# A change to a kernel

A Trainium2 kernel in Tile for eight cores. Each change is traced through the code before it is run; then its result is given, and at the end why.

## The inputs

From the reference program:

~~~python
kernel_name = 'mk_adj_resnorm_d1_adj_r2_ab6410'
_drawn_inputs = setup_float32
def setup_float32(seed: int=0):
    np.random.seed(seed)
    _w = jnp.asarray
    def _rec_inputs():
        import jax
        import jax.numpy as jnp
        _gk = jax.random.key(0)
        x = 7.22e-05 + 1 * jax.random.normal(jax.random.fold_in(_gk, 1), (8, 2048, 128), jnp.float32)
        _a = jax.random.bernoulli(jax.random.fold_in(_gk, 2), 0.0078125, (2048, 2048))
        _a = jnp.logical_or(_a, jnp.swapaxes(_a, -1, -2))
        _a = jnp.logical_or(_a, jnp.eye(2048, dtype=bool))
        _af = _a.astype(jnp.float32)
        _af = _af * jax.random.uniform(jax.random.fold_in(_gk, 3), (2048, 2048), jnp.float32, 0.05, 0.119748)
        adj = _af
        return (x, adj)
    x, adj = _rec_inputs()
    def _L0_gnn_setup():
        import jax, jax.numpy as jnp
        import numpy as np
        B, N, F_IN, F_OUT = (8, 2048, 128, 128)
        key = jax.random.key(0)
        k1, k2, k3 = jax.random.split(key, 3)
        H = jax.random.normal(k1, (B, N, F_IN), dtype=jnp.float32)
        W = jax.random.normal(k2, (F_IN, F_OUT), dtype=jnp.float32) * (1.0 / np.sqrt(F_IN))
        A = jax.random.normal(k3, (N, N), dtype=jnp.float32) * (1.414 * np.sqrt(2.0 / (N + N)))
        return {'H': H, 'W': W, 'A': A}
    _L0_gnn_all = _L0_gnn_setup()
    _L0_gnn_in = {k: v for k, v in _L0_gnn_all.items() if k in ('W',)}
    del _L0_gnn_all
    return {'x': x, 'adj': adj, 'L0_gnn_W': _L0_gnn_in['W']}
def setup_float32(seed=0):
    import zlib
    import numpy as np
    out = dict(_drawn_inputs(seed))
    spreads = {}
    factors = {}
    for name, (base, spread) in spreads.items():
        noise = np.random.default_rng([zlib.crc32(name.encode()), seed]).standard_normal(out[name].shape)
        drawn = base * np.exp(spread * noise) if base else spread * noise
        out[name] = jnp.asarray(drawn.astype(out[name].dtype))
    for name, factor in factors.items():
        out[name] = (out[name] * factor).astype(out[name].dtype)
    return out
def setup_inputs():
    return {k: jnp.asarray(v).astype(jnp.bfloat16) for k, v in setup_float32(0).items()}
~~~

## The kernel

This version passes the check below.

~~~python
import concourse.bass as bass
from concourse import mybir
from concourse.libnrt import PhysicalAddress
from concourse.masks import make_identity
from concourse.replica_groups import get_dma_mask_from_physical, logical_to_physical_core_id
BF = mybir.dt.bfloat16
F32 = mybir.dt.float32
ALU = mybir.AluOpType
ACTF = mybir.ActivationFunctionType
AXX = mybir.AxisListType.X
ENG = mybir.EngineType
XORDER = [0, 7, 1, 6, 2, 5, 4, 3]
HALVED = [7, 6, 5, 4, 3]
ORDERED = {ENG.PE, ENG.Activation, ENG.DVE, ENG.Pool}
B, N, F = 8, 2048, 128
R = 8
ROWS = N // R
EPS = 1e-5
TINY = 1.5e-35
def input_shard_spec():
    return {}
def kernel(tc, ins, outs):
    nc = tc.nc
    x, adj, w = ins["x"], ins["adj"], ins["L0_gnn_W"]
    out = outs[0]
    pid_v = nc.vector.partition_id()
    with (
        tc.sbuf_pool(name="const", bufs=1) as const,
        tc.sbuf_pool(name="work", bufs=3) as work,
        tc.psum_pool(name="psum", bufs=5) as psum,
        tc.psum_pool(name="psumz", bufs=2) as psumz,
        tc.psum_pool(name="psum1", bufs=1) as psum1,
    ):
        with tc.manual_schedule(engines=ORDERED):
            arow = [None] + [const.tile([128, 2, 256], BF, name=f"arow{d}") for d in range(1, 5)]
            acol = [const.tile([128, 2, 256], BF, name=f"acol{d}") for d in range(5)]
            srx = {d: const.tile([128, 2, 256], BF, name=f"srx{d}") for d in range(5, 8)}
            xb = {
                b: const.tile([128, 8, 256], BF, name=f"xb{b}") for b in XORDER
            }
            w_sb = const.tile([128, 128], BF, name="w_sb")
            mine = const.tile([128, 5, 2], F32, name="mine")
            def x_pieces(b, k):
                cuts = {0, 8, 8 - k if k else 4}
                if b == 0:
                    cuts |= {4, 6} | ({2} if k == 4 or k == 0 else set()) if k >= 4 or k == 0 else {2, 4}
                if b in (7, 6, 5):
                    cuts |= {3} if k in (0, 1, 2, 3, 4) else {6 if k == 5 else 4}
                cuts = sorted(cuts)
                return [(lo, hi, (k + lo) % 8) for lo, hi in zip(cuts[:-1], cuts[1:])]
            def x_load(b, k, lo, hi, j):
                xv = x[b].rearrange("(j p t) f -> p j (t f)", t=2, p=128)
                nc.sync.dma_start(out=xb[b][:, lo:hi, :], in_=xv[:, j : j + hi - lo, :])
            ident = const.tile([128, 128], BF, name="ident")
            make_identity(nc, ident[:])
            for arm in tc.SwitchCoreId([ENG.SP, ENG.Pool], n=128):
                k = arm.logical % 8
                own = slice(k * ROWS, (k + 1) * ROWS)
                def load_row(d):
                    j = (k + d) % 8
                    nc.sync.dma_start(
                        out=arow[d][:],
                        in_=adj[own, j * ROWS : (j + 1) * ROWS].rearrange("(h q) m -> q h m", h=2),
                    )
                def load_col(d, eng):
                    j = (k + d) % 8
                    eng.dma_start(
                        out=acol[d][:],
                        in_=adj[j * ROWS : (j + 1) * ROWS, own].rearrange("(p t) n -> p t n", t=2),
                    )
                for d in (2, 3, 4):
                    load_col(d, nc.gpsimd)
                load_col(0, nc.sync)
                load_row(1)
                load_col(1, nc.sync)
                for d in (2, 3, 4):
                    load_row(d)
                for piece in x_pieces(0, k)[:2]:
                    x_load(0, k, *piece)
            yall = {b: const.tile([128, R, 2, 128], BF, name=f"yall{b}") for b in range(B) if b not in HALVED}
            yrecv = {(b, h): const.tile([64, R, 256], BF, name=f"yrecv{b}{h}") for b in HALVED for h in range(2)}
            dext = const.tile([128, 16, 5, 2], F32, name="dext")
            with tc.collective(
                replica_groups=[list(range(8))], shared_outs=[dext[:]] + [t[:] for t in srx.values()] + [t[:] for t in [*yall.values(), *yrecv.values()]],
                sems=5 + 13
            ) as cc:
                dsem, *ysem = cc.sems
                rsem = {d: ysem.pop() for d in (5, 6, 7)}
                lsem = ysem.pop()
                wz = const.tile([128, 512], BF, name="wz")
                nc.vector.memset(wz[:], 0.0)
                ident32 = const.tile([128, 128], F32, name="ident32")
                nc.vector.tensor_copy(ident32[:], ident[:])
                ones = const.tile([128, 1], BF, name="ones")
                nc.vector.memset(ones[:], 1.0)
                warm = const.tile([128, 1], F32, name="warm")
                nc.vector.memset(warm[:], 1.0)
                nc.scalar.activation(warm[:], warm[:], ACTF.Sqrt)
                dyn = const.tile([128, 8], F32, name="dyn")
                nc.vector.memset(dyn[:, bass.ds(pid_v, 1)], 1.0)
                zwarm = psumz.tile([128, 512], F32, name="z")
                for _ in range(5):
                    nc.tensor.matmul(zwarm[:], lhsT=wz[:, 0:128], rhs=wz[:], start=True, stop=True)
                sraw = [const.tile([128, 2, 256], BF, name=f"sraw{d}") for d in range(5)]
                dps = psum1.tile([128, 2], F32, name="dps")
                def s_tile(dst, d, t, first=True):
                    for s in range(2):
                        if d == 0:
                            blk, o = acol[0][:, s, :], dst.rearrange("p (q s) -> p s q", s=2)[:, s, :]
                        else:
                            blk, o = arow[d][:, s, :], dst[:, s * 128 : (s + 1) * 128]
                        nc.tensor.matmul(
                            o,
                            lhsT=blk.rearrange("q (p t) -> q t p", t=2)[:, t, :],
                            rhs=ident[:],
                            start=(first and s == 0),
                            stop=False,
                            skip_group_check=True,
                        )
                    nc.tensor.matmul(
                        dst,
                        lhsT=ident[:],
                        rhs=acol[d][:, t, :],
                        start=False,
                        stop=True,
                        skip_group_check=True,
                    )
                def relu(d, t, sps):
                    part = mine[:, 4 - d, t : t + 1] if d else None
                    if t == (d == 4):
                        nc.scalar.activation(sraw[d][:, t, :], sps, ACTF.Relu, accum_out=part)
                    elif part is None:
                        nc.vector.tensor_scalar(sraw[d][:, t, :], sps, 0.0, None, op0=ALU.max)
                    else:
                        nc.vector.tensor_scalar(sraw[d][:, t, :], sps, 0.0, 0.0, op0=ALU.max, op1=ALU.add, accum_out=part)
                def row_sums(d, t):
                    for s in range(2):
                        nc.tensor.matmul(
                            dps[:, s : s + 1],
                            lhsT=sraw[d][:, t, :].rearrange("p (q s) -> p s q", s=2)[:, s, :],
                            rhs=ones[:],
                            start=(d == 0 and t == 0 and s == 0),
                            stop=(d == 3 and t == 1),
                            skip_group_check=True,
                        )
                def send_blocks():
                    for arm in tc.SwitchCoreId([ENG.Pool], n=128):
                        rank = arm.logical % 8
                        base = arm.logical - rank
                        phys = [logical_to_physical_core_id(base + r, arm.node_id_4) for r in range(8)]
                        for e in (1, 2, 3):
                            to = phys[(rank + e) % 8]
                            dst = PhysicalAddress.from_phys(to, node_id=arm.node_id_4)
                            cc.remote_dma(
                                srx[8 - e][:].rearrange("p t n -> p (t n)"),
                                sraw[e][:].rearrange("p t n -> p (t n)"),
                                remote_sem=rsem[8 - e],
                                local_sem=lsem,
                                pid=dst.pnc,
                                routing_id=dst.rid,
                                dma_engine_mask=get_dma_mask_from_physical(phys[rank], to),
                            )
                todo = []
                for d, t in [(d, t) for d in range(5) for t in range(2)]:
                    sps = psum.tile([128, 512], F32, name="ps")
                    s_tile(sps[:, 0:256], d, t)
                    relu(d, t, sps[:, 0:256])
                    if d < 4:
                        todo.append((d, t))
                    if (d, t) == (1, 1):
                        nc.vector.tensor_copy(xb[0][:, 7, 0:2], sraw[1][:, 1, 0:2])
                    if (d, t) == (3, 1):
                        nc.vector.tensor_copy(xb[0][:, 4, 0:2], sraw[2][:, 1, 0:2])
                        send_blocks()
                    if len(todo) > 3:
                        row_sums(*todo.pop(0))
                while todo:
                    row_sums(*todo.pop(0))
                nc.vector.tensor_scalar(mine[:, 4, :], dps[:, 0:2], TINY, None, op0=ALU.max)
                inc = sum(
                    cc.remote_dma_broadcast_einops(
                        dext[:, c : c + 8].rearrange("p r e s -> p r (e s)"),
                        mine[:].rearrange("p e s -> p (e s)"),
                        remote_sem=dsem,
                        repeat="R p f -> S p R f",
                    )
                    for c in (0, 8)
                )
                for arm in tc.SwitchCoreId([ENG.SP], n=128):
                    k = arm.logical % 8
                    for piece in x_pieces(0, k)[:1:-1]:
                        x_load(0, k, *piece)
                    for piece in x_pieces(7, k):
                        x_load(7, k, *piece)
                    nc.sync.dma_start(out=w_sb[:], in_=w[:, :])
                    for piece in x_pieces(XORDER[2], k):
                        x_load(XORDER[2], k, *piece)
                    for b in XORDER[3:7]:
                        for piece in x_pieces(b, k):
                            x_load(b, k, *piece)
                late_s = {}
                for arm in tc.SwitchCoreId([ENG.Pool], n=128):
                    rank = arm.logical % 8
                    base = arm.logical - rank
                    phys = [logical_to_physical_core_id(base + r, arm.node_id_4) for r in range(8)]
                    for e in (1, 2, 3):
                        mask = get_dma_mask_from_physical(phys[(rank - e) % 8], phys[rank])
                        cc.wait_inc(rsem[8 - e], bin(mask).count("1"), acquire=[srx[8 - e][:]])
                    masks = [get_dma_mask_from_physical(phys[rank], phys[(rank + e) % 8]) for e in (1, 2, 3)]
                    cc.wait_inc(
                        lsem, sum(bin(v).count("1") for v in masks), acquire_for_writing=[sraw[e][:] for e in (1, 2, 3)]
                    )
                spair = [psum.tile([128, 512], F32, name="ps") for _ in range(3)]
                def late_tiles(d):
                    for t in range(2):
                        late_s[d, t] = spair[d - 5][:, t * 256 : (t + 1) * 256]
                        for s in range(2):
                            nc.tensor.matmul(
                                late_s[d, t].rearrange("p (q s) -> p s q", s=2)[:, s, :],
                                lhsT=srx[d][:, s, :].rearrange("q (p t) -> q t p", t=2)[:, t, :],
                                rhs=ident[:],
                                start=(t == 0 and s == 0),
                                stop=(t == 1 and s == 1),
                                skip_group_check=True,
                            )
                late_tiles(7)
                late_tiles(6)
                for _ in range(2):
                    nc.tensor.matmul(zwarm[:], lhsT=wz[:, 0:128], rhs=wz[:], start=True, stop=True)
                cc.wait_inc(dsem, inc, acquire=[dext[:]])
                dall = const.tile([128, 8, 2], F32, name="dall")
                win = dext[:].rearrange("p i e s -> p (i e s)")[:, 40:160]
                gath = bass.AP(win.tensor, win.offset, [list(win.ap[0]), [10, 8], [1, 2], [12, 5]])
                nc.vector.tensor_reduce(dall[:], gath, axis=AXX, op=ALU.add)
                dflat = dall[:].rearrange("p d s -> p (d s)")
                crot = const.tile([128, 16], F32, name="crot")
                dsq = const.tile([128, 2, 16], F32, name="dsq")
                nc.scalar.activation(
                    dsq[:], bass.AP(dflat.tensor, dflat.offset, [list(dflat.ap[0]), [0, 2], [1, 16]]), ACTF.Sqrt
                )
                def inverse(lo, hi):
                    src = dsq[:].rearrange("p c d -> p (c d)")[:, bass.ds(pid_v * 2 + lo, hi - lo)]
                    nc.vector.reciprocal(crot[:, lo:hi], src)
                sp = [const.tile([128, 2, 256], BF, name=f"sp{d}") for d in range(8)]
                epsdh = const.tile([128, 2], F32, name="epsdh")
                dinv = const.tile([128, 2], F32, name="dinv")
                ndinv = const.tile([128, 2], F32, name="ndinv")
                dsafe = const.tile([128, 2], F32, name="dsafe")
                epsd = const.tile([128, 2], F32, name="epsd")
                down = dflat[:, bass.ds(pid_v * 2, 2)]
                nc.vector.scalar_tensor_tensor(dsafe[:], down, TINY, down, op0=ALU.is_le, op1=ALU.add)
                inverse(2, 4)
                inverse(4, 16)
                for _ in range(2):
                    nc.tensor.matmul(zwarm[:, 0:16], lhsT=ident32[:], rhs=dflat, start=True, stop=True)
                late_tiles(5)
                wneg = const.tile([128, 128], BF, name="wneg")
                ORDER = [(d % 8, t) for d in range(1, 9) for t in range(2)]
                class Unit:
                    def __init__(self, b, half=None):
                        self.b, self.half, self.full = b, half, half is None
                        self.split = half == 0 and b in (7, 6, 5)
                        self.n = 2 if self.full else 1
                        self.pool, self.tag = (work, "") if self.full else (const, f"{b}{half}")
                        self.lo, self.hi = (0, 128) if self.full else (half * 64, half * 64 + 64)
                    def scaled_x(self, on_pool=False):
                        self.xd = self.pool.tile([128, self.n, 128], F32, name=f"xd{self.tag}")
                        for s in range(2):
                            o = self.xd[:, s, :] if self.full else self.xd[s * 64 : (s + 1) * 64, 0, :]
                            xo = xb[self.b][self.lo : self.hi, 0, s * 128 : (s + 1) * 128]
                            c = dinv[self.lo : self.hi, s : s + 1]
                            if on_pool:
                                nc.gpsimd.tensor_scalar(o, xo, c, None, op0=ALU.mult)
                            else:
                                nc.scalar.activation(o, xo, ACTF.Copy, scale=c)
                    def start(self):
                        self.z = (psumz if self.full else psum).tile([128, 512], F32, name="z" if self.full else "ps")
                    def main(self, order):
                        for d, t in order:
                            nc.tensor.matmul(
                                self.z[:, 0 : 128 * self.n],
                                lhsT=xb[self.b][:, d, t * 128 : (t + 1) * 128],
                                rhs=sp[d][:, t, 2 * self.lo : 2 * self.hi],
                                start=((d, t) == ORDER[0]),
                                stop=((d, t) == ORDER[-1]),
                            )
                    def copy_z(self):
                        self.zt = self.pool.tile([128, 128 * self.n], BF, name=f"zt{self.tag}")
                        nc.scalar.copy(
                            self.zt[:].rearrange("f (s q) -> f q s", s=2),
                            self.z[:, 0 : 128 * self.n].rearrange("f (q s) -> f q s", s=2),
                        )
                    def project(self):
                        self.ops = psum.tile([128, 512], F32, name="ps")
                        for s in range(self.n):
                            nc.tensor.matmul(
                                self.ops[:, s * 128 : (s + 1) * 128],
                                lhsT=self.zt[:, s * 128 : (s + 1) * 128],
                                rhs=wneg[:],
                                start=(s == 0),
                                stop=True,
                                skip_group_check=True,
                            )
                    def residual(self):
                        self.h = self.pool.tile([128, self.n, 128], BF, name=f"h{self.tag}")
                        nc.vector.scalar_tensor_tensor(
                            self.h[:].rearrange("p s o -> p (s o)"),
                            self.ops[:, 0 : 128 * self.n],
                            0.0,
                            self.xd[:].rearrange("p s o -> p (s o)"),
                            op0=ALU.max,
                            op1=ALU.add,
                        )
                    def stats(self, between=lambda: None):
                        st = self.pool.tile([128, 2, 6], F32, name=f"st{self.tag}")
                        self.mv = self.pool.tile([128, 2, 2], F32, name=f"mv{self.tag}")
                        for s in range(self.n):
                            nc.vector.bn_stats(st[:, s, :], self.h[:, s, :])
                        between()
                        for s in range(self.n):
                            nc.vector.bn_aggr(self.mv[:, s, :], st[:, s, :])
                    def deviation(self):
                        self.rstd = self.pool.tile([128, 2], F32, name=f"rstd{self.tag}")
                        eps = epsd[:] if self.full else epsdh[:, self.half : self.half + 1]
                        for s in range(self.n):
                            nc.scalar.activation(
                                self.rstd[:, s : s + 1], self.mv[:, s, 1:2], ACTF.Sqrt, bias=eps[:, s : s + 1]
                            )
                    def reciprocal(self):
                        nc.vector.reciprocal(self.rstd[:, 0 : self.n], self.rstd[:, 0 : self.n])
                    def normalise(self, s=0):
                        rows, c = slice(0, 128), s
                        if self.full:
                            o = yall[self.b][:, 0, s, :]
                        elif self.split:
                            rows, c = slice(s * 64, (s + 1) * 64), 0
                            o = yrecv[self.b, self.half][:, 0, s * 128 : (s + 1) * 128]
                        else:
                            self.y = const.tile([128, 128], BF, name=f"y{self.tag}")
                            o = self.y[:]
                        nc.vector.tensor_scalar(
                            o,
                            self.h[rows, c, :],
                            self.mv[rows, c, 0:1],
                            self.rstd[rows, c : c + 1],
                            op0=ALU.subtract,
                            op1=ALU.mult,
                        )
                    def keep_own(self):
                        for s in range(2):
                            nc.scalar.copy(
                                yrecv[self.b, self.half][:, 0, s * 128 : (s + 1) * 128],
                                self.y[s * 64 : (s + 1) * 64, :],
                            )
                full = [Unit(b) for b in XORDER if b not in HALVED]
                early = [Unit(7, 0), Unit(6, 0), Unit(5, 0), Unit(4, 0), Unit(4, 1)]
                late = [Unit(3, 0), Unit(3, 1), Unit(5, 1), Unit(6, 1), Unit(7, 1)]
                on_act = {(2, 1), (4, 0), (5, 0), (5, 1), (7, 0), (7, 1)}
                for d, t in ORDER:
                    c = crot[:, 2 * d + t : 2 * d + t + 1]
                    if d >= 5:
                        if (d, t) in on_act:
                            nc.scalar.activation(sp[d][:, t, :], late_s[d, t], ACTF.Copy, scale=c)
                        else:
                            nc.vector.tensor_scalar(sp[d][:, t, :], late_s[d, t], c, None, op0=ALU.mult)
                    elif d == 0:
                        nc.gpsimd.tensor_scalar(sp[d][:, t, :], sraw[d][:, t, :], c, None, op0=ALU.mult)
                    elif (d, t) in on_act:
                        nc.scalar.activation(sp[d][:, t, :], sraw[d][:, t, :], ACTF.Copy, scale=c)
                    else:
                        nc.vector.tensor_scalar(sp[d][:, t, :], sraw[d][:, t, :], c, None, op0=ALU.mult)
                    if (d, t) == (2, 0):
                        inverse(0, 2)
                    if (d, t) == (4, 1):
                        nc.scalar.activation(dinv[:], dsafe[:], ACTF.Sqrt)
                    if (d, t) == (6, 1):
                        nc.vector.tensor_scalar(ndinv[:], dinv[:], -1.0, None, op0=ALU.mult)
                    if d == 0:
                        dg = sp[0][:, t, :].rearrange("p (q s) -> p s q", s=2)[:, t, :]
                        nc.vector.scalar_tensor_tensor(dg, ident[:], ndinv[:, t : t + 1], dg, op0=ALU.mult, op1=ALU.add)
                nc.vector.tensor_scalar(epsd[:], dsafe[:], EPS, None, op0=ALU.mult)
                nc.scalar.mul(wneg[:], w_sb[:], -1.0)
                units = [u for pair in zip(full[:3], early[:3]) for u in pair] + early[3:] + late
                def pair_main(f, h, head, mid):
                    f.start()
                    h.start()
                    f.main(ORDER[:head])
                    mid()
                    f.main(ORDER[head:LAG])
                    for j, step in enumerate(ORDER):
                        h.main([step])
                        f.main(ORDER[j + LAG : j + LAG + 1])
                LAG = 6
                def chain(f, h, then=lambda: None):
                    f.residual()
                    h.residual()
                    f.stats()
                    h.stats()
                    f.deviation()
                    h.deviation()
                    f.reciprocal()
                    f.normalise(0)
                    f.normalise(1)
                    then()
                    h.reciprocal()
                    h.normalise(0)
                    h.normalise(1)
                def hold_last_x():
                    nc.vector.tensor_copy(xb[XORDER[-1]][:, 0, 0:2], sraw[0][:, 0, 0:2])
                    for arm in tc.SwitchCoreId([ENG.SP], n=128):
                        for piece in x_pieces(XORDER[-1], arm.logical % 8):
                            x_load(XORDER[-1], arm.logical % 8, *piece)
                f0, f1, f2 = full
                h0, h1, h2, h3, h4 = early
                l0, l1, l2, l3, l4 = late
                f0.scaled_x()
                for u in (h0, l4, l3):
                    u.scaled_x(on_pool=True)
                pair_main(f0, h0, 5, lambda: None)
                for half in range(2):
                    for s in range(2):
                        nc.vector.tensor_copy(
                            epsdh[s * 64 : (s + 1) * 64, half : half + 1], epsd[half * 64 : (half + 1) * 64, s : s + 1]
                        )
                f0.copy_z()
                h0.copy_z()
                f1.scaled_x()
                h1.scaled_x()
                pair_main(f1, h1, 5, lambda: (f0.project(), h0.project()))
                chain(f0, h0, hold_last_x)
                f1.copy_z()
                h1.copy_z()
                f2.scaled_x()
                pair_main(f2, h2, 5, lambda: (f1.project(), h1.project()))
                h2.scaled_x()
                l2.scaled_x()
                chain(f1, h1)
                h3.scaled_x()
                f2.copy_z()
                h2.copy_z()
                h4.scaled_x()
                h3.start()
                h3.main(ORDER[:8])
                f2.project()
                h3.main(ORDER[8:12])
                h2.project()
                h3.main(ORDER[12:])
                h3.copy_z()
                l0.scaled_x()
                h4.start()
                h4.main(ORDER[:8])
                h3.project()
                h4.main(ORDER[8:])
                f2.residual()
                h2.residual()
                f2.stats()
                h2.stats()
                f2.deviation()
                h4.copy_z()
                h2.deviation()
                l1.scaled_x()
                h3.residual()
                f2.reciprocal()
                f2.normalise(0)
                f2.normalise(1)
                h2.reciprocal()
                h3.stats(lambda: h2.normalise(0))
                def half_main(u, prev):
                    u.start()
                    u.main(ORDER[:8])
                    prev.project()
                    u.main(ORDER[8:])
                def chain_half(u, prev, fill):
                    u.residual()
                    fill()
                    u.stats(prev.reciprocal)
                half_main(l0, h4)
                l0.copy_z()
                h3.deviation()
                chain_half(h4, h3, lambda: h2.normalise(1))
                half_main(l1, l0)
                l1.copy_z()
                h4.deviation()
                chain_half(l0, h4, h3.normalise)
                l0.deviation()
                half_main(l2, l1)
                l2.copy_z()
                h3.keep_own()
                chain_half(l1, l0, h4.normalise)
                l1.deviation()
                half_main(l3, l2)
                l3.copy_z()
                h4.keep_own()
                chain_half(l2, l1, l0.normalise)
                l2.deviation()
                l0.keep_own()
                half_main(l4, l3)
                l4.copy_z()
                l4.project()
                chain_half(l3, l2, l1.normalise)
                l3.deviation()
                l1.keep_own()
                l2.normalise()
                l2.keep_own()
                l4.residual()
                l3.reciprocal()
                l4.stats()
                l4.deviation()
                l3.normalise()
                l3.keep_own()
                l4.reciprocal()
                l4.normalise()
                l4.keep_own()
                outv = out.rearrange("b (r q s) o -> b q r (s o)", r=R, s=2)
                outh = out.rearrange("b (r h q s) o -> b h q r (s o)", r=R, h=2, s=2)
                for arm in tc.SwitchCoreId([ENG.Pool, ENG.SP], n=128):
                    rank = arm.logical % 8
                    base = arm.logical - rank
                    phys = [logical_to_physical_core_id(base + k, arm.node_id_4) for k in range(8)]
                    if rank == 0:
                        cc.wait_entry_barrier(synchronizes=[])
                        total = sum(bin(get_dma_mask_from_physical(phys[k], phys[0])).count("1") for k in range(1, 8))
                        for u, sem in zip(units, ysem):
                            if u.full:
                                cc.wait_inc(sem, total, acquire=[yall[u.b][:]])
                                nc.sync.dma_start(out=outv[u.b], in_=yall[u.b][:].rearrange("q r s o -> q r (s o)"))
                            else:
                                recv = yrecv[u.b, u.half]
                                cc.wait_inc(sem, total if u.split else 2 * total, acquire=[recv[:]])
                                nc.sync.dma_start(out=outh[u.b, u.half], in_=recv[:])
                    else:
                        root = PhysicalAddress.from_phys(phys[0], node_id=arm.node_id_4)
                        for u, sem in zip(units, ysem):
                            if u.full:
                                pieces = [(yall[u.b][:, rank], yall[u.b][:, 0])]
                                pieces = [tuple(v.rearrange("q s o -> q (s o)") for v in pieces[0])]
                            elif u.split:
                                pieces = [(yrecv[u.b, u.half][:, rank], yrecv[u.b, u.half][:, 0])]
                            else:
                                pieces = [
                                    (
                                        yrecv[u.b, u.half][:, rank, s * 128 : (s + 1) * 128],
                                        u.y[s * 64 : (s + 1) * 64, :],
                                    )
                                    for s in range(2)
                                ]
                            for dst, src in pieces:
                                cc.remote_dma(
                                    dst,
                                    src,
                                    remote_sem=sem,
                                    pid=root.pnc,
                                    routing_id=root.rid,
                                    dma_engine_mask=get_dma_mask_from_physical(phys[rank], phys[0]),
                                )
~~~

## The check

Each version is built for the chip and then run in the instruction-level simulator with its race detector on. The run must end, and the outputs must be finite and agree with the reference within bounds. A version can fail by a data race, a semaphore race, a deadlock, NaN or inf, wrong values, a read of memory that it has not written, or a refusal by the build. The simulator fills memory that was never written with NaN and refuses most reads of bytes that still belong to an earlier tile. Tile gives a tile its slot at its first write; tiles of one tag take their slots in the order in which the code first writes them, while other ready work may be reordered; a deadlock over slots is found when the kernel is built.

## Change 1, to the kernel above

~~~diff
--- before.py
+++ after.py
@@ -182,6 +182,7 @@
                         dext[:, c : c + 8].rearrange("p r e s -> p r (e s)"),
                         mine[:].rearrange("p e s -> p (e s)"),
                         remote_sem=dsem,
+                        local_sem=lsem,
                         repeat="R p f -> S p R f",
                     )
                     for c in (0, 8)
@@ -227,6 +228,7 @@
                 late_tiles(6)
                 for _ in range(2):
                     nc.tensor.matmul(zwarm[:], lhsT=wz[:, 0:128], rhs=wz[:], start=True, stop=True)
+                cc.wait_inc(lsem, 2 * nc.gpsimd.remote_dma_broadcast_local_sem_inc, acquire_for_writing=[mine[:]])
                 cc.wait_inc(dsem, inc, acquire=[dext[:]])
                 dall = const.tile([128, 8, 2], F32, name="dall")
                 win = dext[:].rearrange("p i e s -> p (i e s)")[:, 40:160]
~~~

### Trace

1. Hunk 1 adds `local_sem=lsem` to both broadcasts made for `c in (0, 8)`. It touches semaphore `lsem` and the source tile `mine`. Hunk 2 adds `cc.wait_inc(lsem, 2 * nc.gpsimd.remote_dma_broadcast_local_sem_inc, acquire_for_writing=[mine[:]])` just before the `dsem` wait. No tile, bank, tag or shape changes.

2. Who used `lsem` before the change? `lsem = ysem.pop()` takes one semaphore. In `send_blocks`, three `cc.remote_dma` calls for `e in (1, 2, 3)` carry `local_sem=lsem`. One wait consumes it: `cc.wait_inc(lsem, sum(bin(v).count("1") for v in masks), acquire_for_writing=[sraw[e][:] for e in (1, 2, 3)])`, inside the Pool switch. Three producers and one wait for their whole sum leave no ambiguity.

3. Does the pop collide with the output semaphores? `cc.sems` has 18 entries: `dsem` plus 17. Three go to `rsem` and one to `lsem`, leaving 13 in `ysem`. The units are 3 full + 5 early + 5 late = 13, so `zip(units, ysem)` uses exactly the rest. No output DMA increments `lsem`.

4. Who increments `lsem` after the change, and in which order? Call the mask popcounts m1, m2, m3, with sum M, and the broadcast's own increment L. In code order: the sends (+m1, +m2, +m3) at `(d, t) == (3, 1)`; the two broadcasts (+L, +L) after `nc.vector.tensor_scalar(mine[:, 4, :], ...)`; the SP-only loads; then the Pool arm, with the three `rsem` waits and the old `lsem` wait for M; later the new wait for 2L. All five producers are therefore issued before the first `lsem` wait.

5. Can the old wait for M be met by the wrong increments? It is meant for the sends of `sraw[1..3]`. Suppose the sends for e=1 and e=2 have finished reading, e=3 has not, and a broadcast has posted some of its L. The value can then reach M with m3 incomplete. The wait returns and hands back `sraw[3]` while its send may still read it.

6. Does anything force the sends to finish before the broadcasts post? Both kinds are issued through Pool in program order, but the Trainium skill's DMA page states that engines finish independently, that nothing orders DMAs across the 16 engines, and that completion is not FIFO per issuing engine. It also warns of precisely this shape: two DMAs in flight sharing one semaphore let the later one's early completions fill the earlier one's count. No wait on `lsem` stands between `send_blocks()` and the broadcasts.

7. Could the `rsem` waits before it order the local sends? `cc.wait_inc(rsem[8 - e], ..., acquire=[srx[8 - e][:]])` concerns blocks arriving from cores `rank - e`. Those are other cores' sends, and they say nothing of this core's own three completions. The broadcast's dependency on `mine` runs through `dps`, `row_sums` and `sraw`, all local compute, so it does not wait for the sends either. The suspicion holds.

8. Is memory damaged? After the sends, `sraw` is only read, by the scaling loop into `sp` among others; its writers, `relu`, are all earlier. `mine` is also last written before the broadcasts. So an early release would corrupt no values, and a data race on either tile is not what appears. The fault is the semaphore itself: the M wait has two possible sets of increments, which a race detector can report without any wrong byte.

9. Does the new wait hang? The total posted is M + 2L and the total waited is M + 2L, provided L is what each broadcast posts locally. The definition of `remote_dma_broadcast_local_sem_inc` is not printed, nor is the signature of `remote_dma_broadcast_einops`; the name suggests a per-broadcast local amount, matching the factor 2. The wait uses no value that a later instruction must produce, so no cycle forms. Whether the builder accepts the argument cannot be seen.

10. Finding: `lsem` now mixes the broadcasts' completions into a wait that counts only the sends. All five increments are in flight before that wait, on every core that executes it and on every schedule, so the ambiguity does not depend on timing. A refusal over the unseen names is possible but unsupported by the printed lines; wrong values are unlikely because neither tile is rewritten. The forecast is a semaphore race at the Pool wait for `sum(bin(v).count("1") for v in masks)`.

Verdict before the run: it fails with a semaphore race (chance of passing: 8 in 100).

### Result

The version failed with a semaphore race.

~~~text
concourse.bass_interp.WorkerRaceCondition: Worker process crashed during simulation: 2 (exit code 1), 3 (exit code 1), 4 (exit code 1), 6 (exit code 1), 8 (exit code 1)
Worker 2 raised bass_rust.SemaphoreRace: Pool (I-8842) waits for semaphore $115 collective_14_88 >= 40, which can be met by Pool (I-1655) (incremented it to 16), Pool (I-1656) (incremented it to 32), Pool (I-1657) (incremented it to 40) and also by Pool (I-1657) (incremented it to 40), Pool (I-2043) (incremented it to 56), Pool (I-2044) (incremented it to 72): on hardware the wait may pass after either.
(The other workers' errors are in this exception's `raised`, and on stderr.)
~~~

## Trying a fix

Steps 5 and 6 found it: on worker 2, `$115` is `lsem`, 40 the masks' sum, I-1655 to I-1657 likely the sends, and I-2043 and I-2044, 16 each, likely the broadcasts. `local_sem=lsem` set it off; the broadcasts need their own semaphore, with 13 left for `units`.

~~~diff
--- before.py
+++ after.py
@@ -83,9 +83,10 @@
             with tc.collective(
                 replica_groups=[list(range(8))], shared_outs=[dext[:]] + [t[:] for t in srx.values()] + [t[:] for t in [*yall.values(), *yrecv.values()]],
-                sems=5 + 13
+                sems=6 + 13
             ) as cc:
                 dsem, *ysem = cc.sems
                 rsem = {d: ysem.pop() for d in (5, 6, 7)}
                 lsem = ysem.pop()
+                bsem = ysem.pop()
                 wz = const.tile([128, 512], BF, name="wz")
                 nc.vector.memset(wz[:], 0.0)
@@ -183,5 +184,5 @@
                         mine[:].rearrange("p e s -> p (e s)"),
                         remote_sem=dsem,
-                        local_sem=lsem,
+                        local_sem=bsem,
                         repeat="R p f -> S p R f",
                     )
@@ -229,5 +230,5 @@
                 for _ in range(2):
                     nc.tensor.matmul(zwarm[:], lhsT=wz[:, 0:128], rhs=wz[:], start=True, stop=True)
-                cc.wait_inc(lsem, 2 * nc.gpsimd.remote_dma_broadcast_local_sem_inc, acquire_for_writing=[mine[:]])
+                cc.wait_inc(bsem, 2 * nc.gpsimd.remote_dma_broadcast_local_sem_inc, acquire_for_writing=[mine[:]])
                 cc.wait_inc(dsem, inc, acquire=[dext[:]])
                 dall = const.tile([128, 8, 2], F32, name="dall")
~~~

Of the DMAs, only the three sends again increment `lsem`, all counted by its wait. `bsem` gains only the two broadcasts, and its one wait counts both. Of 19 semaphores, one is `dsem`, three go to `rsem`, two are popped for local completions and 13 remain for the outputs. The risks are the size of the unseen increment constant, which should be 16 to match the message, and a limit on the collective's semaphores; both look small. Chance of passing: 90 in 100.

The patched version passed the check.

The pass confirms the four edits together, in the simulator only; the patched version was not run on a chip. The patch cures the shared count: each local semaphore now has one kind of DMA producer and one wait for its whole sum. It keeps the broadcasts' completion count and their overlap with the sends, and gives up one more semaphore. A `block_collective=True` wait for the sends before the broadcasts would also serve, but would hold the broadcasts back.

## Why change 1 failed

The deciding rule is in the message: no wait may be satisfiable by different increments. An increment that the wait does not count is safe when it is ordered after the wait or after the increments counted, and the broadcasts' were ordered after neither. The DMA page of the Trainium skill agrees that DMAs in flight together on one semaphore fill each other's count. Before the change, of the DMAs only the sends incremented `lsem`, so their sum needed all three.

`cc.wait_inc` without `block_collective=True`, as here, itself executes nothing, and nothing later writes `sraw` or `mine`. On a chip an early pass would release no rewritten buffer, and the total over all five is still awaited; only the checker objects.

The trace in hindsight. Steps 4 to 6 decided it: five increments outstanding against a count meant for three. Step 5 is false in "The wait returns and hands back `sraw[3]`": this `cc.wait_inc`, without `block_collective=True`, only declares a count, holds no engine at that line, and no later write of `sraw` exists to be released; step 8 saw the latter. Step 8 is too wide in "its writers, `relu`, are all earlier": `relu(4, 0, ...)` and `relu(4, 1, ...)` write `sraw[4]` after `send_blocks()`, and `row_sums` still reads `sraw` after it. No send reads `sraw[4]`, so its conclusion for `sraw[1]` to `sraw[3]` stands. Step 10 says "on every core", but the exception lists five workers (2, 3, 4, 6, 8); what the others met is not shown.

Step 9 guessed L from a name. The message shows that each broadcast adds 16, and the build accepted both unseen names. Step 3's recount holds: 18 semaphores, 17 after `dsem`, 13 left for 13 units. The patched version raises the 18 to 19 and still leaves 13. Its pass shows no second fault.

To carry over. When a DMA is given a completion semaphore that other DMAs already use, list for each announced count the increments that it does not count, and check that each is ordered after the wait or after the increments that it does count.
